# A change to a kernel

A Trainium2 kernel in raw Bass. Each change is traced through the code before it is run; then its result is given, and at the end why.

## The inputs

From the reference program:

~~~python
kernel_name = 'mk_adaln_ffn_d2_seqx_r8_b1fe20'
~~~

The reference program's inputs, by name, type and shape:

~~~text
x: float32 [8, 128, 512]
itok_B_3_7: int32 [8]
itok_B_1_7: int32 [8]
L0_cond_weight: float32 [8, 512, 512]
L0_ffn_weight: float32 [512, 512]
L0_ffn_bias: float32 [512]
L0_ffn_lora_A: float32 [3, 16, 512]
L0_ffn_lora_B: float32 [3, 512, 16]
L0_ffn_lora_start_indices: int32 [4]
L1_cond_weight: float32 [512, 512]
L1_cond_bias: float32 [512]
L1_cond_lora_a_weights: float32 [8, 16, 512]
L1_cond_lora_b_weights: float32 [8, 512, 16]
L1_cond_scaling_factors: float32 [8]
L1_ffn_W: float32 [512, 512]
L1_ffn_b: float32 [512]
L1_ffn_A: float32 [512, 32]
L1_ffn_Bmat: float32 [32, 512]
L1_ffn_LiMEs: float32 [8, 32]
~~~

## The kernel

This version passes the check below. Parts that the changes do not touch are left out, as marked.

~~~python
from contextlib import ExitStack
import concourse.bass as bass
from concourse import mybir
F32 = mybir.dt.float32
F32R = mybir.dt.float32r
I32 = mybir.dt.int32
ALU = mybir.AluOpType
ACT = mybir.ActivationFunctionType
AX = mybir.AxisListType
P = 128
EPS = 1e-6
GAMMA = 0.5
SOFT_TOPK_TEMP = 0.5
ALPHA = 16.0
NB, S, D = 8, 128, 512
C = D // P
NP = NB // 2
NL0, R0 = 3, 16
NL1, R1 = 8, 16
K0, K1 = NL0 * R0, NL1 * R1
R, NE = 32, 8
NS = R + 2 * NE
SCALING = ALPHA / R
EARLY = {"small": C * NS, "b1": C * K1, "b2c": C, "s": 1, "b3": 1}
AL = {"a_t": C * P, "l_t": NE}
MIDDLE = {"bias": D, "a0": C * K0, "b0": D, "b1c": C}
# ... lines 27 to 30 left out
    at = 0
# ... lines 32 to 35 left out
def build(nc, id0, ids, x, W0, W1, W23, early, al, middle, late, out):
    NW = W0.shape[0]
    ctx = ExitStack()
    with ctx:
        def sb(name, shape, dt=F32):
            return ctx.enter_context(nc.sbuf_tensor(name, shape, dt))
        def sem(name):
            return ctx.enter_context(nc.semaphore(name))
        RING = 3
        w_in = sb("w_in", [P, RING, C * D])
        w_hi = sb("w_hi", [P, 2, C, D], F32R)
        w_lo = sb("w_lo", [P, 2, C, D], F32R)
        w1_hi = sb("w1_hi", [P, C, D], F32R)
        w1_lo = sb("w1_lo", [P, C, D], F32R)
        m_hi = sb("m_hi", [P, C, D], F32R)
        m_lo = sb("m_lo", [P, C, D], F32R)
        x_in = sb("x_in", [P, NP, C, 2 * S])
        x_hi = sb("x_hi", [P, NP, C, 2 * S], F32R)
        x_lo = sb("x_lo", [P, NP, C, 2 * S], F32R)
        c0_row = sb("c0_row", [P, 2, D])
        c0_hi = sb("c0_hi", [P, 2, C, 2 * S], F32R)
        c0_lo = sb("c0_lo", [P, 2, C, 2 * S], F32R)
# ... lines 58 to 61 left out
        a0_t = sb("a0_t", [P, C, 2 * K0], F32R)
        b0_hi = sb("b0_hi", [2 * K0, D], F32R)
# ... lines 64 to 66 left out
        be_hi = sb("be_hi", [K1, D], F32R)
        be_lo = sb("be_lo", [K1, D], F32R)
        ae = sb("ae", [P, C, 2 * NS], F32R)
        bes = sb("bes", [K1, 2 * NS], F32R)
        bm_parts = sb("bm_parts", [P, D], F32R)
        l_diag = sb("l_diag", [NB * NE, NB, R])
        early_t = sb("early_t", [P, width(EARLY)])
        middle_t = sb("middle_t", [P, width(MIDDLE)])
# ... lines 75 to 83 stand in the diff
        group_f = sb("group_f", [P, 3])
        ids_f = sb("ids_f", [P, NB + NL0 + 1])
# ... lines 86 to 92 left out
        r2d = sb("r2d", [2, 2])
# ... lines 94 to 104 left out
        small = early_t[:, place(EARLY, "small")].rearrange("p (c n) -> p c n", n=NS)
        b1_t = early_t[:, place(EARLY, "b1")].rearrange("p (c k) -> p c k", k=K1)
        b2_c = early_t[:, place(EARLY, "b2c")]
        s_c = early_t[:, place(EARLY, "s")]
        b3_c = early_t[:, place(EARLY, "b3")]
        bias_all = middle_t[:, place(MIDDLE, "bias")]
        a0_f = middle_t[:, place(MIDDLE, "a0")].rearrange("p (c k) -> p c k", k=K0)
        b0_f = middle_t[0:2 * K0, place(MIDDLE, "b0")]
# ... lines 113 to 115 left out
        l_rep = late_t[0:NB * NE, place(LATE, "lr")]
        x3 = x_in[:, NP - 1].rearrange("p c s -> p (c s)")
        be_f, bes_f = x3[:, 0:D], x3[:, D:D + NS]
        ae_f = x3[:, D + NS:D + NS + C * NS].rearrange("p (c n) -> p c n", n=NS)
        x2 = x_in[:, NP - 2].rearrange("p c s -> p (c s)")
        al_t = x2[0:R, 0:width(AL)]
# ... lines 122 to 127 stand in the diff
        free = [w_in[:, n] for n in range(RING)]
        z_t = free[0][0:2 * NS, 0:NB * S]
        zr = free[0][:, NB * S:NB * (S + NS)].rearrange("p (b n) -> p b n", n=NS)
        zp = free[0][:, NB * (S + NS):NB * (S + NS + R)].rearrange("p (b r) -> p b r", r=R)
        w_tok = free[0][0:NB * NE, NB * (S + NS + R):NB * (S + NS + R) + S]
        zs = free[1][:, 0:NB * P].rearrange("p (b g r) -> p b g r", b=NB, g=4)
        z_parts = c0_hi[:, 0].rearrange("p c s -> p (c s)").rearrange("p (b s) -> p b s", b=NB)
# ... lines 135 to 146 stand in the diff
        a0_hi_done, a0_done = sem("a0_hi_done"), sem("a0_done")
        b0_hi_done, b0_done = sem("b0_hi_done"), sem("b0_done")
        a1_hi_done, a1_done = sem("a1_hi_done"), sem("a1_done")
        b1_hi_done, b1_lo_done = sem("b1_hi_done"), sem("b1_lo_done")
# ... lines 151 to 158 stand in the diff
        low0_ready, low0_hi_done, low0_lo_done = sem("low0_ready"), sem("low0_hi_done"), sem("low0_lo_done")
        low1_ready, low1_hi_done, low1_lo_done = sem("low1_ready"), sem("low1_hi_done"), sem("low1_lo_done")
        y_ready, x1_summed = sem("y_ready"), sem("x1_summed")
        x1_hi_done, x1_lo_done = sem("x1_hi_done"), sem("x1_lo_done")
        al_ready, small_done = sem("al_ready"), sem("small_done")
        small_hi_done, small_lo_done = sem("small_hi_done"), sem("small_lo_done")
        bias_ready, be_ready, smalls_ready = sem("bias_ready"), sem("be_ready"), sem("smalls_ready")
        bias_done, be_scaled, be_done, ae_saved = sem("bias_done"), sem("be_scaled"), sem("be_done"), sem("ae_saved")
        ae_ready, aet_ready, aet_saved = sem("ae_ready"), sem("aet_ready"), sem("aet_saved")
        ae_summed, ae_done, bsm_step = sem("ae_summed"), sem("ae_done"), sem("bsm_step")
        bes_saved, bes_summed, bes_done = sem("bes_saved"), sem("bes_summed"), sem("bes_done")
# ... lines 170 to 173 left out
        rb_ready, lg_step, sub_done, ex_done = sem("rb_ready"), sem("lg_step"), sem("sub_done"), sem("ex_done")
# ... lines 175 to 183 left out
        def columns(step):
            return slice(0, D) if step < NB - 1 else slice(D // 2 * (step - NB + 1), D // 2 * (step - NB + 2))
        def f32(ap):
            return ap.bitcast(F32)
        def w23_in(c, which):
            at = 2 * D * (c % 2) + D * which
            return w_in[:, c // 2, at:at + D]
        order = [0, 1, "w1"] + list(range(2, NB))
        def w_slot(b):
            n = order.index(b)
            return (n + 2) % RING, 16 * (n // RING + 1)
        def raw(b, h):
            half = C * D // 2
            return w_in[:, w_slot(b)[0], half * h:half * (h + 1)].rearrange("p (c d) -> p c d", d=D)
        def part(ap, h):
            return ap[:, 2 * h:2 * h + 2]
# ... lines 200 to 262 stand in the diff
                sp.dma_start(out[b][:, at], out_sb[:, b % 4, at]).then_inc(out_stored[b % 4], 16)
            for n in range(4):
# ... lines 265 to 303 stand in the diff
                                    channel_multiplier=1).then_inc(ldiag_step, 1)
            pool.wait_ge(ldiag_step, 1)
# ... lines 306 to 318 stand in the diff
                act.wait_ge(x_landed[i], 16)
                nc.scalar.copy(x_hi[:, i], x_in[:, i]).then_inc(x_hi_done, 1)
            def w_high(b, half=range(2)):
                slot, landed = w_slot(b)
                for h in half:
                    if b >= 2 and h == 0:
                        act.wait_ge(c0_ready, b - 1)
                    elif b == 1 and h == 0:
                        act.wait_ge(ae_ready, 1)
                    act.wait_ge(w_landed[slot][h], landed)
# ... lines 329 to 335 stand in the diff
            def m_high(m):
                act.wait_ge(m_ready, m + 1)
                nc.scalar.copy(m_hi[:, m], bank[m][:]).then_inc(m_hi_done, 1)
            def low0_high(i):
# ... lines 340 to 343 left out
                for j in range(2):
                    at = slice(S * j, S * (j + 1))
                    last = nc.scalar.activation(low0_hi[:, at], bank[6][0:2 * K0, at], ACT.Copy,
                                                scale=mask0[0:2 * K0, 2 * i + j:2 * i + j + 1])
                last.then_inc(low0_hi_done, 1)
            def low1_high(i):
                act.wait_ge(low1_ready, i + 1)
                for j in range(2):
                    b = 2 * i + j
                    last = nc.scalar.activation(low1_hi[:, b], bank[7][:, S * j:S * (j + 1)], ACT.Copy,
# ... lines 354 to 359 stand in the diff
                    act.wait_ge(c0t_ready, b - 1)
                act.wait_ge(c0_ready, b + 1)
                nc.scalar.copy(c0_row[:, b % 2], bank[b % 2][:]).then_inc(c0_saved, 1)
            def c0_high(b):
                if b >= 4:
                    act.wait_ge(y_ready, 2 * (b // 2 - 1))
                act.wait_ge(c0t_ready, b + 1)
                nc.scalar.copy(tok(c0_hi[:, (b // 2) % 2], b),
                               bank[2 + b % 2][:].rearrange("p (c s) -> p c s", s=S)).then_inc(c0t_hi_done, 1)
# ... lines 369 to 410 stand in the diff
            nc.scalar.copy(bes[:, 0:NS], bes_f).then_inc(bes_saved, 1)
            act.wait_ge(ae_summed, 1)
            nc.scalar.copy(ae[:, :, 0:NS], ae_f).then_inc(ae_saved, 1)
            nc.scalar.copy(bm_parts[:], bm4).then_inc(bm_hi_done, 1)
            for i in range(1, NP):
# ... lines 416 to 440 left out
            nc.scalar.activation(gate[:], gate[:], ACT.Exp, scale=-1.0 / SOFT_TOPK_TEMP).then_inc(gate_exp, 1)
            act.wait_ge(zp_hi_done, 1)
            hi2 = f32(zp_hi[:]).unsqueeze(2).to_broadcast([P, NB, 2, R])
            nc.scalar.copy(zs[:, :, 0:2, :], hi2).then_inc(zs_hi_done, 1)
            act.wait_ge(zst_ready, 1)
            nc.scalar.copy(z_parts[:, 0:4], bank[4][:].rearrange("p (b s) -> p b s", s=S)).then_inc(zst_saved, 1)
            act.wait_ge(zst_ready, 2)
# ... lines 448 to 461 stand in the diff
                dve.wait_ge(c0t_hi_done, b + 1)
                nc.vector.tensor_tensor(tok(c0_lo[:, (b // 2) % 2], b),
                                        bank[2 + b % 2][:].rearrange("p (c s) -> p c s", s=S),
                                        f32(tok(c0_hi[:, (b // 2) % 2], b)), ALU.subtract).then_inc(c0t_lo_done, 1)
            def low0_low(i):
# ... lines 467 to 469 left out
                for j in range(2):
                    at = slice(S * j, S * (j + 1))
                    last = nc.vector.scalar_tensor_tensor(low0_lo[:, at], bank[6][0:2 * K0, at],
                                                          mask0[0:2 * K0, 2 * i + j:2 * i + j + 1],
                                                          f32(low0_hi[:, at]), ALU.mult, ALU.subtract)
                last.then_inc(low0_lo_done, 1)
            def low1_low(i):
                dve.wait_ge(low1_hi_done, i + 1)
                for j in range(2):
                    b = 2 * i + j
                    last = nc.vector.scalar_tensor_tensor(low1_lo[:, b], bank[7][:, S * j:S * (j + 1)],
                                                          mask1[:, b:b + 1], f32(low1_hi[:, b]),
                                                          ALU.mult, ALU.subtract)
                last.then_inc(low1_lo_done, 1)
            def small_saved(i):
                dve.wait_ge(zt_ready, i + 1)
                nc.vector.tensor_scalar(z_t[:, 2 * S * i:2 * S * (i + 1)],
                                        bank[ZT_BANK[i]][0:2 * NS, 0:2 * S],
                                        bias_small[:, 0:1], None, ALU.add).then_inc(zt_saved, 1)
            def m_low(m):
# ... lines 490 to 500 stand in the diff
                    y = bank[4 + h][:, 2 * S * (m % 2):2 * S * (m % 2 + 1)]
                    last = nc.vector.scalar_tensor_tensor(x_in[:, i, m], y, bias1_c[:, m:m + 1], x_in[:, i, m],
                                                          ALU.add, ALU.add)
                last.then_inc(x1_summed, 1)
            steps = [0]
            def masks():
                def step(ins):
                    steps[0] += 1
                    ins.then_inc(mask_step, 1)
                dve.wait_ge(iota_done, 1)
                step(nc.vector.tensor_copy(part_f[:], iota_i[:, 0:1]))
                step(nc.vector.tensor_copy(batch_f[:], iota_i[:, 1:1 + NB]))
                dve.wait_ge(ids_landed, 16)
                step(nc.vector.tensor_copy(ids_f[:], ids_i[:]))
                step(nc.vector.tensor_scalar(iota_i[:, 0:1], iota_i[:, 0:1], 4, None, ALU.logical_shift_right))
                dve.wait_ge(mask_step, steps[0])
                step(nc.vector.tensor_copy(group_f[:, 0:1], iota_i[:, 0:1]))
                step(nc.vector.tensor_scalar(group_f[:, 1:2], part_f[:], float(K0), float(-NL0), ALU.is_ge, ALU.mult))
                starts_f = ids_f[:, NB:]
                step(nc.vector.tensor_tensor(started[:], starts_f.unsqueeze(1).to_broadcast([P, NB, NL0 + 1]),
                                             batch_f[:].unsqueeze(2).to_broadcast([P, NB, NL0 + 1]), ALU.is_le))
                dve.wait_ge(mask_step, steps[0])
                step(nc.vector.tensor_reduce(seg_f[:], started[:], AX.X, ALU.add))
                step(nc.vector.scalar_tensor_tensor(group_f[:, 2:3], group_f[:, 0:1], 2.0, group_f[:, 1:2],
                                                    ALU.add, ALU.add))
                dve.wait_ge(mask_step, steps[0])
                nc.vector.tensor_scalar(mask0[:], seg_f[:], group_f[:, 2:3], None, ALU.is_equal)
# ... lines 528 to 561 stand in the diff
            nc.vector.tensor_reduce(bias_small[:], bank[4][0:2 * NS, 2 * NS:2 * NS + 2], AX.X,
                                    ALU.add).then_inc(bsm_step, 1)
# ... lines 564 to 590 stand in the diff
                    dve.wait_ge(bm_hi_done, 1)
                    for a in (1, 3):
                        at = slice(R * a, R * (a + 1))
# ... lines 594 to 602 stand in the diff
                                            ALU.subtract).then_inc(bes_done, 1)
                    dve.wait_ge(ae_saved, 2)
# ... lines 605 to 611 stand in the diff
            low0_low(NP - 1)
            low1_low(NP - 2)
            x1_sum(NP - 1, 0)
            x1_sum(NP - 1, 1)
            def small_sum(h):
                dve.wait_ge(zr_ready, h + 1)
                ps = bank[ZR_BANK[h]][:, 0:4 * 2 * NS].rearrange("p (b n) -> p b n", n=2 * NS)
                nc.vector.tensor_copy(zr[:, 4 * h:4 * h + 4], ps[:, :, 0:NS]).then_inc(zr_step, 1)
# ... lines 620 to 626 stand in the diff
            small_saved(3)
            small_sum(1)
            dve.wait_ge(zr_done, 2)
            nc.vector.tensor_reduce(top[:], zr[:, :, R:NS].rearrange("p b (g e) -> p g b e", g=2), AX.XY, ALU.max,
# ... lines 631 to 639 left out
            nc.vector.tensor_scalar(r2d[:], ident[0:2, 0:2], r2[:, 0:1], GAMMA, ALU.mult, ALU.mult).then_inc(r_done, 1)
            dve.wait_ge(rb_ready, 1)
            nc.vector.tensor_copy(r_b[:], bank[4][:, S:S + 2]).then_inc(lg_step, 1)
            dve.wait_ge(lg_step, 1)
            nc.vector.tensor_scalar(lgd[:], zr[:, :, R + NE:NS], r_b[:, 1:2], None, ALU.mult).then_inc(lg_step, 1)
            dve.wait_ge(lg_step, 2)
            nc.vector.scalar_tensor_tensor(lg[:], zr[:, :, R:R + NE], r_b[:, 0:1], lgd[:], ALU.mult,
                                           ALU.add).then_inc(lg_step, 1)
# ... lines 648 to 701 left out
        def _(pe):
            mm = nc.tensor.matmul
            def product(o, parts, start=True, stop=True):
                for n, (st, mv) in enumerate(parts):
                    ins = mm(o, st, mv, start=start and n == 0, stop=stop and n == len(parts) - 1)
                return ins
            def three(hi, lo, mhi, mlo):
                return [(hi, mhi), (hi, mlo), (lo, mhi)]
            def wide(o, at, parts):
                for n, (st, mv) in enumerate(parts):
                    ins = mm(o[:, at:at + mv.shape[-1]], st, mv, start=n == 0, stop=n == len(parts) - 1)
                return ins
            def layer_a(b):
                i = b // 2
                if b >= 2:
                    pe.wait_ge(c0_saved, b - 1)
                else:
                    pe.wait_ge(m_lo_done, b + 1)
                pe.wait_ge(x_hi_done, i + 1)
# ... lines 721 to 727 stand in the diff
                    last = product(bank[b % 2][:], parts, start=h == 0, stop=h == 1)
                last.then_inc(c0_ready, 1)
            def turn_c0(b):
                pe.wait_ge(c0_saved, b + 1)
                if b >= 2:
                    pe.wait_ge(c0t_lo_done, b - 1)
                elif b == 1:
                    pe.wait_ge(m_lo_done, C)
                else:
                    pe.wait_ge(ae_summed, 1)
                for c in range(C):
                    last = nc.tensor.transpose(bank[2 + b % 2][:, S * c:S * (c + 1)], chunk(c0_row[:, b % 2], c),
                                               ident[:])
                last.then_inc(c0t_ready, 1)
            def low0(i):
# ... lines 743 to 748 left out
                parts = []
                for c in range(C):
                    parts += [(a0_t[:, c], c0_hi[:, i % 2, c]), (a0_t[:, c], c0_lo[:, i % 2, c])]
                product(bank[6][0:2 * K0, 0:2 * S], parts).then_inc(low0_ready, 1)
            def layer_b(i, h):
                if i >= 1:
# ... lines 755 to 762 stand in the diff
                else:
                    pe.wait_ge(ae_saved, 1)
                for m in (2 * h, 2 * h + 1):
                    o = bank[4 + h][:, 2 * S * (m % 2):2 * S * (m % 2 + 1)]
                    parts = []
# ... lines 768 to 772 left out
                    last = product(o, three(chunk(b0_hi[:], m), chunk(b0_lo[:], m), low0_hi[:], low0_lo[:]),
                                   start=False)
                last.then_inc(y_ready, 1)
            def low1(i):
                pe.wait_ge(x1_lo_done, 2 * i + 2)
                if i >= 1:
                    pe.wait_ge(low1_lo_done, i)
                else:
                    pe.wait_ge(a1_done, 1)
                    pe.wait_ge(be_scaled, 1)
                parts = []
                for c in range(C):
                    parts += three(a1_hi[:, c], a1_lo[:, c], x_hi[:, i, c], x_lo[:, i, c])
                product(bank[7][:, 0:2 * S], parts).then_inc(low1_ready, 1)
            def m_chunk(c):
                pe.wait_ge(w2_hi_done, c + 1)
                pe.wait_ge(w3_hi_done, c + 1)
                for m in range(C):
                    mm(bank[m][:], chunk(w_hi[:, 1, c], m), w1_hi[:, c], start=c == 0, stop=False)
                pe.wait_ge(w3_lo_done, c + 1)
                for m in range(C):
                    mm(bank[m][:], chunk(w_hi[:, 1, c], m), w1_lo[:, c], start=False, stop=False)
# ... lines 795 to 807 stand in the diff
            pe.wait_ge(small_lo_done, 1)
            parts = []
# ... lines 810 to 834 stand in the diff
                last = nc.tensor.transpose(bank[2][:, 2 * NS * c:2 * NS * (c + 1)], chunk(ae_rows, c),
# ... lines 836 to 845 stand in the diff
                layer_b(i - 1, 0)
                turn_c0(2 * i)
                layer_a(2 * i + 1)
                layer_b(i - 1, 1)
                turn_c0(2 * i + 1)
            def small_outputs(i):
                parts = []
# ... lines 853 to 856 left out
                product(bank[ZT_BANK[i]][0:2 * NS, 0:2 * S], parts).then_inc(zt_ready, 1)
            def turn_small(i):
# ... lines 859 to 863 left out
                if i % 2 == 1:
                    last.then_inc(zr_ready, 1)
# ... lines 866 to 886 left out
            pe.wait_ge(x1_summed, 2 * NP - 1)
            small_outputs(2)
            pe.wait_ge(low0_lo_done, NP)
            turn_small(0)
            turn_small(1)
            pe.wait_ge(be_done, 1)
# ... lines 893 to 895 left out
            pe.wait_ge(x1_summed, 2 * NP)
# ... lines 897 to 903 left out
            nc.tensor.transpose(bank[4][0:2, 0:S], top[:], ident[:]).then_inc(topt_ready, 1)
# ... lines 905 to 911 stand in the diff
            nc.tensor.transpose(bank[5][0:NB * NE, 0:S], wgt[:].rearrange("p b e -> p (b e)"),
                                ident[:]).then_inc(wt_ready, 1)
# ... lines 914 to 921 left out
            for b in range(NB):
                last = nc.tensor.transpose(bank[4 + b // 4][:, S * (b % 4):S * (b % 4 + 1)],
                                           zs[:, b].rearrange("p g r -> p (g r)"), ident[:])
                if b % 4 == 3:
                    last.then_inc(zst_ready, 1)
# ... lines 927 to 936 left out
ZR_BANK = [6, 2]
OUT_BANK = [0, 1, 3, 2, 7, 6, 0, 1, 3]
# ... lines 939 to 955 left out
    small = np.zeros((P, C, NS), np.float32)
# ... lines 957 to 961 left out
    ids = np.concatenate([v["itok_B_1_7"], v["L0_ffn_lora_start_indices"]]).astype(np.int32)
# ... lines 963 to 988 left out
~~~

## The check

Each version is built for the chip and then run in the instruction-level simulator with its race detector on. The run must end, and the outputs must be finite and agree with the reference within bounds. A version can fail by a data race, a semaphore race, a deadlock, NaN or inf, wrong values, a read of memory that it has not written, or a refusal by the build. The simulator fills memory that was never written with NaN and refuses most reads of bytes that still belong to an earlier tile.

## Change 1, to the kernel above

~~~diff
--- before.py
+++ after.py
@@ -75,9 +75,11 @@
         late_t = sb("late_t", [P, width(LATE)])
         bias_small = sb("bias_small", [2 * NS, 1])
         b2_parts = sb("b2_parts", [P, C, 2], F32R)
+        warm = sb("warm", [P, D], mybir.dt.bfloat16)
         ident = sb("ident", [P, P])
         ident_r = sb("ident_r", [P, P], F32R)
-        ones2 = sb("ones2", [2, P])
+        ones_f = sb("ones_f", [P, P])
+        ones_r = sb("ones_r", [P, P], F32R)
         ids_i = sb("ids_i", [P, NB + NL0 + 1], I32)
         iota_i = sb("iota_i", [P, 1 + NB], I32)
         part_f = sb("part_f", [P, 1])
@@ -122,6 +124,9 @@
         a_t = al_t[:, place(AL, "a_t")].rearrange("p (c k) -> p c k", k=P)
         l_t = al_t[:, place(AL, "l_t")]
         ae_rows = c0_row[0:2 * NS, 1]
+        bw = c0_row[:, 0]
+        bw_hi = c0_lo[:, 0, 0:2].rearrange("p c s -> p (c s)")
+        bw_lo = c0_lo[:, 0, 2:4].rearrange("p c s -> p (c s)")
         b1_hi = c0_hi[:, 1, 0:2].rearrange("p c s -> p (c s)").rearrange("p (c k) -> p c k", k=K1)
         b1_lo = c0_hi[:, 1, 2:4].rearrange("p c s -> p (c s)").rearrange("p (c k) -> p c k", k=K1)
         small_parts = c0_hi[:, 0, :, 0:2 * NS]
@@ -135,12 +140,15 @@
         out_sb = free[2].rearrange("p (n d) -> p n d", d=D)
         bank = [ctx.enter_context(nc.psum_tensor(f"bank{n}", [P, D], F32)) for n in range(8)]
         w23_landed = [sem(f"w23_landed{c}") for c in range(C)]
+        w2_0_landed = sem("w2_0_landed")
         w_landed = [[sem(f"w_landed{n}_{h}") for h in range(2)] for n in range(RING)]
         x_landed = [sem(f"x_landed{i}") for i in range(NP)]
         early_landed, al_landed, ids_landed = sem("early_landed"), sem("al_landed"), sem("ids_landed")
         middle_landed, late_landed = sem("middle_landed"), sem("late_landed")
         out_stored = [sem(f"out_stored{n}") for n in range(4)]
         ident_zero, ident_done, iota_done = sem("ident_zero"), sem("ident_done"), sem("iota_done")
+        warm_done, ones_r_done = sem("warm_done"), sem("ones_r_done")
+        bw_step, bw_hi_done, bw_lo_done = sem("bw_step"), sem("bw_hi_done"), sem("bw_lo_done")
         ones_done, ldiag_step = sem("ones_done"), sem("ldiag_step")
         ident_r_done, bm_hi_done, bm_done = sem("ident_r_done"), sem("bm_hi_done"), sem("bm_done")
         mask_step, masks_done = sem("mask_step"), sem("masks_done")
@@ -151,8 +159,8 @@
         b2_hi_done, b2_lo_done = sem("b2_hi_done"), sem("b2_lo_done")
         w2_hi_done, w2_lo_done = sem("w2_hi_done"), sem("w2_lo_done")
         w3_hi_done, w3_lo_done = sem("w3_hi_done"), sem("w3_lo_done")
-        w_hi_done, w_lo0_done, w_lo1_done = sem("w_hi_done"), sem("w_lo0_done"), sem("w_lo1_done")
-        w1_hi_done, w1_lo0_done, w1_lo1_done = sem("w1_hi_done"), sem("w1_lo0_done"), sem("w1_lo1_done")
+        w_hi_done, w_lo_done = sem("w_hi_done"), sem("w_lo_done")
+        w1_hi_done, w1_lo_done = sem("w1_hi_done"), sem("w1_lo_done")
         x_hi_done, x_lo_done = sem("x_hi_done"), sem("x_lo_done")
         c0_ready, c0_saved = sem("c0_ready"), sem("c0_saved")
         c0t_ready, c0t_hi_done, c0t_lo_done = sem("c0t_ready"), sem("c0t_hi_done"), sem("c0t_lo_done")
@@ -200,63 +208,32 @@
         block = ctx.enter_context(nc.Block())
         @block.sync
         def _(sp):
-            which = {}
-            def read_ids(batches):
-                for b in batches:
-                    which[b] = sp.value_load(id0[0:1, b:b + 1], min_val=0, max_val=NW - 1)
             def load_x(i):
                 sp.dma_start(x_in[:, i].rearrange("p c s -> p (c s)"), x[i]).then_inc(x_landed[i], 16)
-            def load_w(b):
-                slot = w_slot(b)[0]
-                n = order.index(b)
-                if n in (1, 2):
-                    sp.wait_ge(w2_lo_done, 2 * n)
-                    sp.wait_ge(w3_lo_done, 2 * n)
-                elif n >= 3 and order[n - 3] == "w1":
-                    sp.wait_ge(w1_hi_done, 2)
-                    sp.wait_ge(w1_lo0_done, 1)
-                    sp.wait_ge(w1_lo1_done, 1)
-                elif n >= 3:
-                    sp.wait_ge(w_hi_done, 2 * order[n - 3] + 2)
-                    sp.wait_ge(w_lo0_done, order[n - 3] + 1)
-                    sp.wait_ge(w_lo1_done, order[n - 3] + 1)
-                half = C * D // 2
-                for h in range(2):
-                    dst = w_in[:, slot, half * h:half * (h + 1)]
-                    if b == "w1":
-                        sp.dma_start(dst, W1[:, half * h:half * (h + 1)]).then_inc(w_landed[slot][h], 16)
-                    else:
-                        src = W0[bass.ds(which[b], 1), :, half * h:half * (h + 1)]
-                        sp.dma_start(dst.unsqueeze(1), src.rearrange("w p n -> p w n")).then_inc(w_landed[slot][h], 16)
             for c in range(C):
                 at = 2 * D * (c % 2)
-                sp.dma_start(w_in[:, c // 2, at:at + 2 * D], W23[c]).then_inc(w23_landed[c], 16)
-            sp.dma_start(al_t, al).then_inc(al_landed, 16)
-            sp.dma_start(early_t[:], early).then_inc(early_landed, 16)
-            sp.dma_start(ids_i[:], ids).then_inc(ids_landed, 16)
+                if c == 0:
+                    sp.dma_start(w_in[:, 0, D:2 * D], W23[0][:, D:2 * D]).then_inc(w23_landed[0], 16)
+                    sp.dma_start(w_in[:, 0, 0:D], W23[0][:, 0:D]).then_inc(w2_0_landed, 16)
+                else:
+                    sp.dma_start(w_in[:, c // 2, at:at + 2 * D], W23[c]).then_inc(w23_landed[c], 16)
             load_x(0)
-            read_ids((0, 1))
-            load_w(0)
-            load_w(1)
-            load_w("w1")
+            slot, half = w_slot("w1")[0], C * D // 2
+            sp.wait_ge(w2_lo_done, 4)
+            sp.wait_ge(w3_lo_done, 4)
+            sp.wait_ge(bw_step, 4)
+            for h in range(2):
+                sp.dma_start(w_in[:, slot, half * h:half * (h + 1)],
+                             W1[:, half * h:half * (h + 1)]).then_inc(w_landed[slot][h], 16)
             sp.dma_start(middle_t[:], middle).then_inc(middle_landed, 16)
             load_x(1)
-            read_ids((2, 3))
-            load_w(2)
             sp.dma_start(late_t[:], late).then_inc(late_landed, 16)
-            load_w(3)
-            read_ids((4, 5))
-            load_w(4)
             sp.wait_ge(al_ready, 1)
             load_x(2)
-            read_ids((6, 7))
-            load_w(5)
             sp.wait_ge(be_done, 1)
             sp.wait_ge(bes_done, 1)
             sp.wait_ge(ae_done, 1)
             load_x(3)
-            load_w(6)
-            load_w(7)
             for step in range(NB + 1):
                 b, at = min(step, NB - 1), columns(step)
                 sp.wait_ge(out_done, step + 1)
@@ -265,39 +242,38 @@
                 sp.wait_ge(out_stored[n], 32 if n < 3 else 48)
         @block.gpsimd
         def _(pool):
+            def load_w(b):
+                which = pool.value_load(id0[0:1, b:b + 1], min_val=0, max_val=NW - 1)
+                slot = w_slot(b)[0]
+                n = order.index(b)
+                if n == 1:
+                    pool.wait_ge(w2_lo_done, 2)
+                    pool.wait_ge(w3_lo_done, 2)
+                    pool.wait_ge(bw_step, 2)
+                elif n >= 3 and order[n - 3] == "w1":
+                    pool.wait_ge(w1_hi_done, 2)
+                    pool.wait_ge(w1_lo_done, 2)
+                elif n >= 3:
+                    pool.wait_ge(w_hi_done, 2 * order[n - 3] + 2)
+                    pool.wait_ge(w_lo_done, 2 * order[n - 3] + 2)
+                half = C * D // 2
+                for h in range(2):
+                    dst = w_in[:, slot, half * h:half * (h + 1)]
+                    src = W0[bass.ds(which, 1), :, half * h:half * (h + 1)]
+                    pool.dma_start(dst.unsqueeze(1), src.rearrange("w p n -> p w n")).then_inc(w_landed[slot][h], 16)
+            pool.dma_start(ids_i[:], ids).then_inc(ids_landed, 16)
+            pool.dma_start(al_t, al).then_inc(al_landed, 16)
+            pool.dma_start(early_t[:], early).then_inc(early_landed, 16)
+            nc.gpsimd.iota(iota_i[:, 0:1], [[0, 1]], base=0, channel_multiplier=1)
+            nc.gpsimd.iota(iota_i[:, 1:1 + NB], [[1, NB]], base=0, channel_multiplier=0).then_inc(iota_done, 1)
+            load_w(0)
             nc.gpsimd.memset(ident[:], 0.0).then_inc(ident_zero, 1)
             pool.wait_ge(ident_zero, 1)
             nc.gpsimd.affine_select(out=ident[:], in_=ident[:], compare_op=ALU.not_equal, fill=1.0, base=0,
                                     pattern=[[-1, P]], channel_multiplier=1).then_inc(ident_done, 1)
-            nc.gpsimd.memset(ones2[:], 1.0).then_inc(ones_done, 1)
-            nc.gpsimd.iota(iota_i[:, 0:1], [[0, 1]], base=0, channel_multiplier=1)
-            nc.gpsimd.iota(iota_i[:, 1:1 + NB], [[1, NB]], base=0, channel_multiplier=0).then_inc(iota_done, 1)
-            def x_low(i):
-                pool.wait_ge(x_hi_done, i + 1)
-                nc.gpsimd.tensor_tensor(x_lo[:, i], x_in[:, i], f32(x_hi[:, i]), ALU.subtract).then_inc(x_lo_done, 1)
-            def x1_low(i, h):
-                pool.wait_ge(x1_hi_done, 2 * i + h + 1)
-                nc.gpsimd.tensor_tensor(part(x_lo[:, i], h), part(x_in[:, i], h), f32(part(x_hi[:, i], h)),
-                                        ALU.subtract).then_inc(x1_lo_done, 1)
-            def w_low(b):
-                if b >= 2:
-                    pool.wait_ge(c0_ready, b - 1)
-                elif b == 1:
-                    pool.wait_ge(ae_ready, 1)
-                pool.wait_ge(w_hi_done, 2 * b + 2)
-                nc.gpsimd.tensor_tensor(part(w_lo[:, b % 2], 1), raw(b, 1), f32(part(w_hi[:, b % 2], 1)),
-                                        ALU.subtract).then_inc(w_lo1_done, 1)
-            x_low(0)
-            w_low(0)
-            w_low(1)
-            pool.wait_ge(bias_ready, 1)
-            pool.wait_ge(w1_hi_done, 2)
-            nc.gpsimd.tensor_tensor(part(w1_lo[:], 1), raw("w1", 1), f32(part(w1_hi[:], 1)),
-                                    ALU.subtract).then_inc(w1_lo1_done, 1)
-            x_low(1)
-            w_low(2)
-            pool.wait_ge(be_scaled, 2)
-            nc.gpsimd.tensor_tensor(be_lo[:], be_f, f32(be_hi[:]), ALU.subtract).then_inc(be_done, 1)
+            nc.gpsimd.memset(ones_f[:], 1.0).then_inc(ones_done, 1)
+            load_w(1)
+            load_w(2)
             pool.wait_ge(late_landed, 16)
             nc.gpsimd.affine_select(out=l_diag[:], in_=l_rep.unsqueeze(1).to_broadcast([NB * NE, NB, R]),
                                     compare_op=ALU.is_ge, fill=0.0, base=0, pattern=[[-NE, NB], [0, R]],
@@ -306,13 +282,8 @@
             nc.gpsimd.affine_select(out=l_diag[:], in_=l_diag[:], compare_op=ALU.is_ge, fill=0.0,
                                     base=NE - 1, pattern=[[NE, NB], [0, R]],
                                     channel_multiplier=-1).then_inc(ldiag_step, 1)
-            for i in range(1, NP):
-                w_low(2 * i + 1)
-                if i + 1 < NP:
-                    x_low(i + 1)
-                    w_low(2 * i + 2)
-                x1_low(i - 1, 0)
-                x1_low(i - 1, 1)
+            for b in range(3, NB):
+                load_w(b)
         @block.scalar
         def _(act):
             def x_high(i):
@@ -329,7 +300,7 @@
                     nc.scalar.copy(part(w_hi[:, b % 2], h), raw(b, h)).then_inc(w_hi_done, 1)
             def w1_high():
                 slot, landed = w_slot("w1")
-                act.wait_ge(bias_ready, 1)
+                act.wait_ge(be_ready, 1)
                 for h in range(2):
                     act.wait_ge(w_landed[slot][h], landed)
                     nc.scalar.copy(part(w1_hi[:], h), raw("w1", h)).then_inc(w1_hi_done, 1)
@@ -354,6 +325,8 @@
                                                 scale=mask1[:, b:b + 1])
                 last.then_inc(low1_hi_done, 1)
             def save_c0(b):
+                if b == 0:
+                    act.wait_ge(bw_lo_done, 1)
                 if b == 1:
                     act.wait_ge(aet_ready, 1)
                 if b >= 2:
@@ -369,42 +342,46 @@
             def x1_high(i, h):
                 act.wait_ge(x1_summed, 2 * i + h + 1)
                 nc.scalar.copy(part(x_hi[:, i], h), part(x_in[:, i], h)).then_inc(x1_hi_done, 1)
-            act.wait_ge(ident_done, 1)
-            nc.scalar.copy(ident_r[:], ident[:]).then_inc(ident_r_done, 1)
             for c in range(C):
                 act.wait_ge(w23_landed[c], 16)
                 nc.scalar.copy(w1_hi[:, c], w23_in(c, 1)).then_inc(w3_hi_done, 1)
-                nc.scalar.copy(w_hi[:, 1, c], w23_in(c, 0)).then_inc(w2_hi_done, 1)
-            act.wait_ge(early_landed, 16)
+                if c >= 1:
+                    nc.scalar.copy(w_hi[:, 1, c], w23_in(c, 0)).then_inc(w2_hi_done, 1)
+                if c == 1:
+                    act.wait_ge(early_landed, 16)
+                    act.wait_ge(al_ready, 1)
+                    nc.scalar.copy(small[:, :, R + NE:NS],
+                                   bank[4][:, 0:C * NE].rearrange("p (c e) -> p c e", e=NE)).then_inc(small_done, 1)
+                    act.wait_ge(small_done, 1)
+                    nc.scalar.copy(small_parts[:, :, 0:NS], small).then_inc(small_hi_done, 1)
             nc.scalar.copy(b1_hi, b1_t).then_inc(b1_hi_done, 1)
-            act.wait_ge(al_ready, 1)
-            nc.scalar.copy(small[:, :, R + NE:NS],
-                           bank[4][:, 0:C * NE].rearrange("p (c e) -> p c e", e=NE)).then_inc(small_done, 1)
-            act.wait_ge(small_done, 1)
-            nc.scalar.copy(small_parts[:, :, 0:NS], small).then_inc(small_hi_done, 1)
+            act.wait_ge(ident_done, 1)
+            nc.scalar.copy(ident_r[:], ident[:]).then_inc(ident_r_done, 1)
             x_high(0)
             w_high(0)
+            act.wait_ge(bw_step, 4)
+            nc.scalar.copy(bw_hi, bw).then_inc(bw_hi_done, 1)
             for m in range(C):
                 m_high(m)
             w_high(1)
             act.wait_ge(ae_ready, 1)
             nc.scalar.copy(ae_rows, bank[5][0:2 * NS, :]).then_inc(ae_saved, 1)
+            save_c0(0)
             act.wait_ge(be_ready, 1)
             nc.scalar.activation(be_f, bank[7][:], ACT.Copy, scale=s_c).then_inc(be_scaled, 1)
             act.wait_ge(be_scaled, 1)
             nc.scalar.copy(be_hi[:], be_f).then_inc(be_scaled, 1)
-            w1_high()
-            act.wait_ge(smalls_ready, 1)
-            nc.scalar.activation(bes_f, bank[4][:, 0:NS], ACT.Copy, scale=s_c).then_inc(bes_saved, 1)
-            x_high(1)
-            act.wait_ge(middle_landed, 16)
-            nc.scalar.copy(a0_t[:, :, 0:K0], a0_f).then_inc(a0_hi_done, 1)
-            save_c0(0)
-            nc.scalar.copy(b0_hi[:], b0_f).then_inc(b0_hi_done, 1)
             w_high(2)
             save_c0(1)
             c0_high(0)
+            act.wait_ge(smalls_ready, 1)
+            nc.scalar.activation(bes_f, bank[4][:, 0:NS], ACT.Copy, scale=s_c).then_inc(bes_saved, 1)
+            w1_high()
+            act.wait_ge(middle_landed, 16)
+            nc.scalar.copy(a0_t[:, :, 0:K0], a0_f).then_inc(a0_hi_done, 1)
             c0_high(1)
+            x_high(1)
+            nc.scalar.copy(b0_hi[:], b0_f).then_inc(b0_hi_done, 1)
             act.wait_ge(late_landed, 16)
             nc.scalar.copy(a1_hi[:], a1_f).then_inc(a1_hi_done, 1)
             act.wait_ge(bes_summed, 1)
@@ -448,14 +425,18 @@
             nc.scalar.copy(z_parts[:, 4:8], bank[5][:].rearrange("p (b s) -> p b s", s=S)).then_inc(zst_saved, 1)
         @block.vector
         def _(dve):
+            def x_low(i):
+                dve.wait_ge(x_hi_done, i + 1)
+                nc.vector.tensor_tensor(x_lo[:, i], x_in[:, i], f32(x_hi[:, i]), ALU.subtract).then_inc(x_lo_done, 1)
             def w_low(b):
                 if b >= 2:
                     dve.wait_ge(c0_ready, b - 1)
                 elif b == 1:
                     dve.wait_ge(ae_ready, 1)
-                dve.wait_ge(w_hi_done, 2 * b + 1)
-                nc.vector.tensor_tensor(part(w_lo[:, b % 2], 0), raw(b, 0), f32(part(w_hi[:, b % 2], 0)),
-                                        ALU.subtract).then_inc(w_lo0_done, 1)
+                for h in range(2):
+                    dve.wait_ge(w_hi_done, 2 * b + h + 1)
+                    nc.vector.tensor_tensor(part(w_lo[:, b % 2], h), raw(b, h), f32(part(w_hi[:, b % 2], h)),
+                                            ALU.subtract).then_inc(w_lo_done, 1)
             def c0_low(b):
                 if b >= 4:
                     dve.wait_ge(y_ready, 2 * (b // 2 - 1))
@@ -490,11 +471,10 @@
                 dve.wait_ge(m_hi_done, m + 1)
                 nc.vector.tensor_tensor(m_lo[:, m], bank[m][:], f32(m_hi[:, m]),
                                         ALU.subtract).then_inc(m_lo_done, 1)
-            def x1_low(i):
-                for h in range(2):
-                    dve.wait_ge(x1_hi_done, 2 * i + h + 1)
-                    nc.vector.tensor_tensor(part(x_lo[:, i], h), part(x_in[:, i], h), f32(part(x_hi[:, i], h)),
-                                            ALU.subtract).then_inc(x1_lo_done, 1)
+            def x1_low(i, h):
+                dve.wait_ge(x1_hi_done, 2 * i + h + 1)
+                nc.vector.tensor_tensor(part(x_lo[:, i], h), part(x_in[:, i], h), f32(part(x_hi[:, i], h)),
+                                        ALU.subtract).then_inc(x1_lo_done, 1)
             def x1_sum(i, h):
                 dve.wait_ge(y_ready, 2 * i + h + 1)
                 for m in (2 * h, 2 * h + 1):
@@ -528,34 +508,54 @@
                 nc.vector.tensor_scalar(mask1[:], ids_f[:, 0:NB], group_f[:, 0:1], None,
                                         ALU.is_equal).then_inc(masks_done, 1)
                 dve.wait_ge(masks_done, 1)
+            nc.vector.memset(warm[:], 0.0).then_inc(warm_done, 1)
+            masks()
             for c in range(C):
+                if c == 0:
+                    dve.wait_ge(w2_0_landed, 16)
+                    nc.vector.tensor_copy(w_hi[:, 1, 0], w23_in(0, 0)).then_inc(w2_hi_done, 1)
                 dve.wait_ge(w3_hi_done, c + 1)
                 nc.vector.tensor_tensor(w1_lo[:, c], w23_in(c, 1), f32(w1_hi[:, c]),
                                         ALU.subtract).then_inc(w3_lo_done, 1)
                 dve.wait_ge(w2_hi_done, c + 1)
                 nc.vector.tensor_tensor(w_lo[:, 1, c], w23_in(c, 0), f32(w_hi[:, 1, c]),
                                         ALU.subtract).then_inc(w2_lo_done, 1)
-            dve.wait_ge(early_landed, 16)
+                dve.wait_ge(early_landed, 16)
+                if c == 0:
+                    nc.vector.tensor_scalar(bw, w23_in(c, 1), b2_c[:, c:c + 1], None, ALU.mult).then_inc(bw_step, 1)
+                else:
+                    dve.wait_ge(bw_step, c)
+                    nc.vector.scalar_tensor_tensor(bw, w23_in(c, 1), b2_c[:, c:c + 1], bw, ALU.mult,
+                                                   ALU.add).then_inc(bw_step, 1)
+                if c == 1:
+                    dve.wait_ge(small_hi_done, 1)
+                    nc.vector.tensor_tensor(small_parts[:, :, NS:2 * NS], small, f32(small_parts[:, :, 0:NS]),
+                                            ALU.subtract).then_inc(small_lo_done, 1)
             nc.vector.tensor_copy(b2_parts[:, :, 0], b2_c).then_inc(b2_hi_done, 1)
             dve.wait_ge(b2_hi_done, 1)
             nc.vector.tensor_tensor(b2_parts[:, :, 1], b2_c, f32(b2_parts[:, :, 0]),
                                     ALU.subtract).then_inc(b2_lo_done, 1)
             dve.wait_ge(b1_hi_done, 1)
             nc.vector.tensor_tensor(b1_lo, b1_t, f32(b1_hi), ALU.subtract).then_inc(b1_lo_done, 1)
-            dve.wait_ge(small_hi_done, 1)
-            nc.vector.tensor_tensor(small_parts[:, :, NS:2 * NS], small, f32(small_parts[:, :, 0:NS]),
-                                    ALU.subtract).then_inc(small_lo_done, 1)
-            masks()
+            dve.wait_ge(ones_done, 1)
+            nc.vector.tensor_copy(ones_r[:], ones_f[:]).then_inc(ones_r_done, 1)
+            x_low(0)
             w_low(0)
+            dve.wait_ge(bw_hi_done, 1)
+            nc.vector.tensor_tensor(bw_lo, bw, f32(bw_hi), ALU.subtract).then_inc(bw_lo_done, 1)
             for m in range(C):
                 m_low(m)
             w_low(1)
             dve.wait_ge(bias_ready, 1)
             dve.wait_ge(middle_landed, 16)
             nc.vector.tensor_tensor(bias_all, bank[6][:], bias_all, ALU.add).then_inc(bias_done, 1)
-            dve.wait_ge(w1_hi_done, 1)
-            nc.vector.tensor_tensor(part(w1_lo[:], 0), raw("w1", 0), f32(part(w1_hi[:], 0)),
-                                    ALU.subtract).then_inc(w1_lo0_done, 1)
+            dve.wait_ge(aet_ready, 1)
+            aet = bank[2][:, 0:2 * C * NS].rearrange("p (c n) -> p c n", n=2 * NS)
+            nc.vector.tensor_copy(ae_f, aet[:, :, 0:NS]).then_inc(aet_saved, 1)
+            dve.wait_ge(aet_saved, 1)
+            nc.vector.tensor_tensor(ae_f, aet[:, :, NS:], ae_f, ALU.add).then_inc(ae_summed, 1)
+            w_low(2)
+            c0_low(0)
             dve.wait_ge(bes_saved, 1)
             nc.vector.scalar_tensor_tensor(bes_f, bank[4][:, NS:2 * NS], s_c, bes_f, ALU.mult,
                                            ALU.add).then_inc(bes_summed, 1)
@@ -564,27 +564,25 @@
             dve.wait_ge(bsm_step, 1)
             nc.vector.tensor_tensor(bias_small[R:R + NE], bias_small[R:R + NE], b3_c[R:R + NE],
                                     ALU.add).then_inc(bsm_step, 1)
+            for h in range(2):
+                dve.wait_ge(w1_hi_done, h + 1)
+                nc.vector.tensor_tensor(part(w1_lo[:], h), raw("w1", h), f32(part(w1_hi[:], h)),
+                                        ALU.subtract).then_inc(w1_lo_done, 1)
             dve.wait_ge(a0_hi_done, 1)
             nc.vector.tensor_tensor(a0_t[:, :, K0:2 * K0], a0_f, f32(a0_t[:, :, 0:K0]),
                                     ALU.subtract).then_inc(a0_done, 1)
-            dve.wait_ge(aet_ready, 1)
-            aet = bank[2][:, 0:2 * C * NS].rearrange("p (c n) -> p c n", n=2 * NS)
-            nc.vector.tensor_copy(ae_f, aet[:, :, 0:NS]).then_inc(aet_saved, 1)
-            dve.wait_ge(aet_saved, 1)
-            nc.vector.tensor_tensor(ae_f, aet[:, :, NS:], ae_f, ALU.add).then_inc(ae_summed, 1)
+            c0_low(1)
+            x_low(1)
             dve.wait_ge(b0_hi_done, 1)
             nc.vector.tensor_tensor(b0_lo[:], b0_f, f32(b0_hi[:]), ALU.subtract).then_inc(b0_done, 1)
-            w_low(2)
-            c0_low(0)
-            c0_low(1)
             for i in range(1, NP):
-                if i >= 2:
-                    w_low(2 * i + 1)
+                w_low(2 * i + 1)
                 low0_low(i - 1)
                 if i == 1:
-                    w_low(2 * i + 1)
                     dve.wait_ge(a1_hi_done, 1)
                     nc.vector.tensor_tensor(a1_lo[:], a1_f, f32(a1_hi[:]), ALU.subtract).then_inc(a1_done, 1)
+                    dve.wait_ge(be_scaled, 2)
+                    nc.vector.tensor_tensor(be_lo[:], be_f, f32(be_hi[:]), ALU.subtract).then_inc(be_done, 1)
                 if i >= 2:
                     low1_low(i - 2)
                 if i == 2:
@@ -594,9 +592,9 @@
                         nc.vector.tensor_tensor(bm_parts[at], bm4[at], f32(bm_parts[at]),
                                                 ALU.subtract).then_inc(bm_done, 1)
                 x1_sum(i - 1, 0)
+                c0_low(2 * i)
                 if i + 1 < NP:
                     w_low(2 * i + 2)
-                c0_low(2 * i)
                 if i == 1:
                     dve.wait_ge(bes_saved, 2)
                     nc.vector.tensor_tensor(bes[:, NS:2 * NS], bes_f, f32(bes[:, 0:NS]),
@@ -605,7 +603,11 @@
                     nc.vector.tensor_tensor(ae[:, :, NS:2 * NS], ae_f, f32(ae[:, :, 0:NS]),
                                             ALU.subtract).then_inc(ae_done, 1)
                 x1_sum(i - 1, 1)
+                x1_low(i - 1, 0)
+                if i + 1 < NP:
+                    x_low(i + 1)
                 c0_low(2 * i + 1)
+                x1_low(i - 1, 1)
             dve.wait_ge(bsm_step, 2)
             small_saved(0)
             small_saved(1)
@@ -620,7 +622,8 @@
                 dve.wait_ge(zr_step, h + 1)
                 nc.vector.tensor_tensor(zr[:, 4 * h:4 * h + 4], ps[:, :, NS:2 * NS], zr[:, 4 * h:4 * h + 4],
                                         ALU.add).then_inc(zr_done, 1)
-            x1_low(NP - 1)
+            x1_low(NP - 1, 0)
+            x1_low(NP - 1, 1)
             small_saved(2)
             low1_low(NP - 1)
             small_sum(0)
@@ -721,7 +724,7 @@
                 pe.wait_ge(x_lo_done, i + 1)
                 for h in range(2):
                     pe.wait_ge(w_hi_done, 2 * b + h + 1)
-                    pe.wait_ge((w_lo0_done, w_lo1_done)[h], b + 1)
+                    pe.wait_ge(w_lo_done, 2 * b + h + 1)
                     parts = []
                     for c in (2 * h, 2 * h + 1):
                         parts += three(tok(x_hi[:, i, c], b), tok(x_lo[:, i, c], b), w_hi[:, b % 2, c], w_lo[:, b % 2, c])
@@ -755,8 +758,7 @@
                     pe.wait_ge(x1_summed, 2 * (i - 1) + h + 1)
                 elif h == 0:
                     pe.wait_ge(w1_hi_done, 2)
-                    pe.wait_ge(w1_lo0_done, 1)
-                    pe.wait_ge(w1_lo1_done, 1)
+                    pe.wait_ge(w1_lo_done, 2)
                     pe.wait_ge(bes_summed, 1)
                     pe.wait_ge(bsm_step, 1)
                     pe.wait_ge(b0_done, 1)
@@ -795,13 +797,16 @@
                 pe.wait_ge(w2_lo_done, c + 1)
                 for m in range(C):
                     mm(bank[m][:], chunk(w_lo[:, 1, c], m), w1_hi[:, c], start=False, stop=False)
-            for c in range(C - 1):
+            pe.wait_ge(warm_done, 1)
+            for _ in range(8):
+                mm(bank[5][:], warm[:, 0:P], warm[:], start=True, stop=True)
+            for c in range(C):
                 m_chunk(c)
-            pe.wait_ge(al_landed, 16)
-            for c in range(C):
-                last = mm(bank[4][:, NE * c:NE * (c + 1)], a_t[:, c], l_t, start=True, stop=True)
-            last.then_inc(al_ready, 1)
-            m_chunk(C - 1)
+                if c == 0:
+                    pe.wait_ge(al_landed, 16)
+                    for k in range(C):
+                        last = mm(bank[4][:, NE * k:NE * (k + 1)], a_t[:, k], l_t, start=True, stop=True)
+                    last.then_inc(al_ready, 1)
             pe.wait_ge(ident_r_done, 1)
             for m in range(C):
                 mm(chunk(bank[m][:], m), ident_r[:], ident_r[:], start=False, stop=True).then_inc(m_ready, 1)
@@ -810,25 +815,15 @@
             for c in range(C):
                 parts += [(small_parts[:, c], w_hi[:, 1, c]), (small_parts[:, c], w_lo[:, 1, c])]
             product(bank[5][0:2 * NS, :], parts).then_inc(ae_ready, 1)
+            layer_a(0)
+            pe.wait_ge(bw_lo_done, 1)
+            pe.wait_ge(ones_r_done, 1)
+            product(bank[6][:], [(ones_r[:], bw_hi), (ones_r[:], bw_lo)]).then_inc(bias_ready, 1)
             pe.wait_ge(b1_lo_done, 1)
             parts = []
             for c in range(C):
                 parts += three(b1_hi[:, c], b1_lo[:, c], w1_hi[:, c], w1_lo[:, c])
             product(bank[7][:], parts).then_inc(be_ready, 1)
-            pe.wait_ge(b2_lo_done, 1)
-            parts = []
-            for c in range(C):
-                hi, lo = (b2_parts[:, c, k:k + 1].to_broadcast([P, P]) for k in (0, 1))
-                parts += three(hi, lo, w1_hi[:, c], w1_lo[:, c])
-            product(bank[6][:], parts).then_inc(bias_ready, 1)
-            pe.wait_ge(small_done, 1)
-            parts = []
-            for c in range(C):
-                parts += [(b1_hi[:, c], small_parts[:, c]), (b1_lo[:, c], small_parts[:, c, 0:NS])]
-            wide(bank[4], 0, parts)
-            product(bank[4][0:2 * NS, 2 * NS:2 * NS + 2],
-                    [(small_parts[:, c], b2_parts[:, c]) for c in range(C)]).then_inc(smalls_ready, 1)
-            layer_a(0)
             pe.wait_ge(ae_saved, 1)
             pe.wait_ge(m_lo_done, 3)
             for c in range(C):
@@ -836,10 +831,19 @@
                                            ident[0:2 * NS, 0:2 * NS])
             last.then_inc(aet_ready, 1)
             layer_a(1)
+            pe.wait_ge(small_done, 1)
+            pe.wait_ge(b2_lo_done, 1)
+            parts = []
+            for c in range(C):
+                parts += [(b1_hi[:, c], small_parts[:, c]), (b1_lo[:, c], small_parts[:, c, 0:NS])]
+            wide(bank[4], 0, parts)
+            product(bank[4][0:2 * NS, 2 * NS:2 * NS + 2],
+                    [(small_parts[:, c], b2_parts[:, c]) for c in range(C)]).then_inc(smalls_ready, 1)
             turn_c0(0)
-            turn_c0(1)
             for i in range(1, NP):
                 layer_a(2 * i)
+                if i == 1:
+                    turn_c0(1)
                 low0(i - 1)
                 if i >= 2:
                     low1(i - 2)
@@ -905,7 +909,7 @@
             second_layer(1, range(3, C))
             pe.wait_ge(r_done, 1)
             pe.wait_ge(ones_done, 1)
-            mm(bank[4][:, S:S + 2], ones2[:], r2d[:], start=True, stop=True).then_inc(rb_ready, 1)
+            mm(bank[4][:, S:S + 2], ones_f[0:2], r2d[:], start=True, stop=True).then_inc(rb_ready, 1)
             second_layer(2)
             second_layer(3)
             pe.wait_ge(wgt_done, 1)
~~~

### Trace

1. Hunks in order.
 - Buffers: adds `warm` (bf16), `ones_f`, `ones_r`; drops `ones2`.
 - Views: `bw` is `c0_row[:, 0]`; `bw_hi`/`bw_lo` are `c0_lo[:, 0]`.
 - Semaphores: adds `w2_0_landed`, `warm_done`, `ones_r_done`, `bw_*`; merges the `w_lo0/w_lo1` and `w1_lo0/w1_lo1` pairs.
 - SP: loses the W0, `al`, `early` and `ids` loads; splits chunk 0 of W23 in two DMAs.
 - Pool: issues W0, `ids`, `al`, `early`; loses every subtract.
 - ACT: `w1_high` gated by `be_ready`; chunk 0 of W2 no longer copied; small parts move to c == 1; `save_c0(0)` earlier; `x_high(1)` moves after `c0_high(1)`.
 - DVE: takes all low parts, copies W2 chunk 0, builds `bw`, moves `masks()` first.
 - PE: warm matmuls on bank 5, `al` product after chunk 0, bias from `ones_r`, `layer_a(0)` earlier, smalls after `layer_a(1)`, `turn_c0(1)` after `layer_a(2)`.

2. Warm matmuls. `nc.vector.memset(warm[:], 0.0).then_inc(warm_done, 1)` writes all [128, 512]; PE waits `warm_done, 1`. Stationary is 128 columns, moving 512, output one bank of fp32. Bank 5 is next written by the `ae` product with its own start, on the same engine, whose matmuls finish in program order. Closed.

3. W2 chunk 0. Who increments `w2_hi_done`? DVE at c == 0: `nc.vector.tensor_copy(w_hi[:, 1, 0], w23_in(0, 0)).then_inc(w2_hi_done, 1)`, after `w2_0_landed, 16`. ACT for c = 1, 2, 3: `nc.scalar.copy(w_hi[:, 1, c], ...).then_inc(w2_hi_done, 1)`. Before the change all four came from ACT, in order. Now two engines share the count.

4. Is ACT's c = 1 increment ordered after DVE's? ACT runs: wait `w23_landed[0]`, copy W3 chunk 0; wait `w23_landed[1]`, copy W3 chunk 1, copy W2 chunk 1 with the increment. The waits `early_landed` and `al_ready` come after that increment. Nothing on ACT's path mentions `w2_0_landed` or any DVE semaphore. DVE must first finish `masks()`, which waits on `iota_done` and `ids_landed` from the Pool queue. The Trainium skill, "DMA: Bandwidth & Descriptors", says only the full completion count shows landing. So either increment can be the first.

5. Which waits does this reach? PE in `m_chunk(0)`: `pe.wait_ge(w2_hi_done, c + 1)` is a wait for 1, then `w3_hi_done` 1, then a matmul with stationary `w_hi[:, 1, 0]`. `w3_lo_done` is waited for only after that first group. If ACT's increment supplies the 1, the matmul reads `w_hi[:, 1, 0]` before DVE writes it. DVE's own `dve.wait_ge(w2_hi_done, 1)` is also satisfiable by ACT's increment while its copy is in flight; the skill's Vector page says a same-engine read after write needs the semaphore. Waits 2, 3 and 4 are safer: ACT's c = 2 copy sits behind `al_ready`, which follows `m_chunk(0)`. The wait for 1 is met by different increments, with no line closing it.

6. Other shared semaphores. `w_landed[1]`: W1 from SP brings 16; b = 4 (n = 5) from Pool waits `w1_hi_done, 2` and `w1_lo_done, 2`, so it is ordered. `w_lo_done`, `x_lo_done` and `x1_lo_done` have only DVE now.

7. Slot reuse. Slot 0 holds chunks 0 and 1; `load_w(1)` waits `w2_lo_done` 2, `w3_lo_done` 2, `bw_step` 2. Slot 1 waits for 4 of each. Slot 2 is fresh for b = 0. b = 2 (n = 3) reuses slot 2 after `w_hi_done` 2 and `w_lo_done` 2. All closed.

8. `bw`: the sum of W3 chunk times `b2_c` over four chunks, waits `bw_step` c. `save_c0(0)` overwrites `c0_row[:, 0]` after `bw_lo_done, 1`, and ACT waits for `ae_saved`'s predecessor chain only on its own bytes (`c0_row` row 1). PE reads `bw_hi`/`bw_lo` for bank 6 before `turn_c0(0)`, whose `c0t_ready` gates `c0_low(0)`. `ones_r` comes from `ones_f` after `ones_done`. `ones_f[0:2]` matches `r2d`'s two partitions. Sound.

9. `w1_high` overwrites W3 parts after `be_ready`. PE reads W3 last in the `be` product; the bias no longer reads it. DVE's `bw` reads raw slots, not `w1_hi`. Closed.

10. ACT against PE around step i = 1. PE: `turn_c0(0)`, then `layer_a(2)`, then `turn_c0(1)`. `layer_a(2)` has i = 1 and `pe.wait_ge(x_hi_done, i + 1)`, a wait for 2. ACT increments `x_hi_done` once per `x_high`; `x_high(0)` gives 1. The second is `x_high(1)`, now after `c0_high(1)`, which does `act.wait_ge(c0t_ready, b + 1)`, a wait for 2. `c0t_ready` is 1 after `turn_c0(0)`; the second comes from `turn_c0(1)`, behind `layer_a(2)`. PE needs ACT, ACT needs PE: a closed cycle.

11. Does DVE or another engine break it? No other line increments `x_hi_done` or `c0t_ready`. DVE also has `c0_low(1)` before `x_low(1)`, so it stalls too. This hang is reached on every schedule that gets so far.

12. Ranking. Two faults stand. The `w2_hi_done` count of 1 is met at the first weight chunk, at the start of the run; that the two increments are unordered holds on every schedule, although the harmful interleaving is only possible. The PE/ACT cycle is certain but lies much later, after `ae`, `be` and `c0` products. A race detector that judges ordering should object at the first, before the run can stall; if it tolerates a count fed by two engines, the run ends in the hang. The forecast is a failure, by semaphore race first, with deadlock the close second.

Verdict before the run: it fails with a semaphore race (chance of passing: 2 in 100).

### Result

The version failed with a semaphore race.

~~~text
SemaphoreRace: DVE (I-535) waits for semaphore $149 w2_hi_done >= 1, which can be met by DVE (I-531) (incremented it to 1) and also by Activation (I-314) (incremented it to 2): on hardware the wait may pass after either.
~~~

## Trying a fix

Steps 4 and 5 found it: `w2_hi_done >= 1` on DVE (I-535) may count DVE's I-531 or Activation's I-314, which nothing orders. Activation must see DVE's increment before adding its own. Step 10's `layer_a(2)`/`c0_high(1)` cycle needs mending too, including `x_low(1)`.

~~~diff
--- before.py
+++ after.py
@@ -347,4 +347,5 @@
                 nc.scalar.copy(w1_hi[:, c], w23_in(c, 1)).then_inc(w3_hi_done, 1)
                 if c >= 1:
+                    act.wait_ge(w2_hi_done, c)
                     nc.scalar.copy(w_hi[:, 1, c], w23_in(c, 0)).then_inc(w2_hi_done, 1)
                 if c == 1:
@@ -380,6 +381,6 @@
             act.wait_ge(middle_landed, 16)
             nc.scalar.copy(a0_t[:, :, 0:K0], a0_f).then_inc(a0_hi_done, 1)
+            x_high(1)
             c0_high(1)
-            x_high(1)
             nc.scalar.copy(b0_hi[:], b0_f).then_inc(b0_hi_done, 1)
             act.wait_ge(late_landed, 16)
@@ -572,6 +573,6 @@
             nc.vector.tensor_tensor(a0_t[:, :, K0:2 * K0], a0_f, f32(a0_t[:, :, 0:K0]),
                                     ALU.subtract).then_inc(a0_done, 1)
+            x_low(1)
             c0_low(1)
-            x_low(1)
             dve.wait_ge(b0_hi_done, 1)
             nc.vector.tensor_tensor(b0_lo[:], b0_f, f32(b0_hi[:]), ALU.subtract).then_inc(b0_done, 1)
~~~

ACT's increment to 2 now follows DVE's increment to 1, so the wait for 1 has one source; DVE's copy needs nothing from ACT, so no cycle arises. `x_high(1)` and `x_low(1)` now precede the waits that need `turn_c0(1)`, so `layer_a(2)` can start. The printed order then runs through step i = 1. The remaining risk is ACT's left-out loop against DVE's new order. Chance of passing: 77 in 100.

The patched version stopped with an error in the simulator.

~~~text
RuntimeError: Attempt to update semaphore #107 w_landed1_0 in software dma but it must start at 0 and instead its value is 16
~~~

### A second try, on top of the first

The first fault is gone: the earlier SemaphoreRace did not recur, and the run reached a fault it hid. The message names `w_landed1_0`, that is `w_landed[1][0]`, at 16 when a software DMA first updates it. SP's W1 load supplies those 16. `order` puts "w1" at n = 2 and batch 4 at n = 5, both in slot 1; the change moved `load_w` to Pool, so batch 4 updates the same semaphore by software DMA. Step 6 checked only the order. `w_landed[1][1]` has the same slip; slots 0 and 2 are filled by Pool alone. W1 needs its own pair of semaphores, which keeps it on SP. Slot 1 then counts one load fewer: 16 for n = 5 and 32 for n = 8.

~~~diff
--- before.py
+++ after.py
@@ -143,4 +143,5 @@
         w2_0_landed = sem("w2_0_landed")
         w_landed = [[sem(f"w_landed{n}_{h}") for h in range(2)] for n in range(RING)]
+        w1_landed = [sem(f"w1_landed{h}") for h in range(2)]
         x_landed = [sem(f"x_landed{i}") for i in range(NP)]
         early_landed, al_landed, ids_landed = sem("early_landed"), sem("al_landed"), sem("ids_landed")
@@ -200,5 +201,5 @@
         def w_slot(b):
             n = order.index(b)
-            return (n + 2) % RING, 16 * (n // RING + 1)
+            return (n + 2) % RING, 16 * (n // RING + (n % RING != 2))
         def raw(b, h):
             half = C * D // 2
@@ -225,5 +226,5 @@
             for h in range(2):
                 sp.dma_start(w_in[:, slot, half * h:half * (h + 1)],
-                             W1[:, half * h:half * (h + 1)]).then_inc(w_landed[slot][h], 16)
+                             W1[:, half * h:half * (h + 1)]).then_inc(w1_landed[h], 16)
             sp.dma_start(middle_t[:], middle).then_inc(middle_landed, 16)
             load_x(1)
@@ -300,8 +301,7 @@
                     nc.scalar.copy(part(w_hi[:, b % 2], h), raw(b, h)).then_inc(w_hi_done, 1)
             def w1_high():
-                slot, landed = w_slot("w1")
                 act.wait_ge(be_ready, 1)
                 for h in range(2):
-                    act.wait_ge(w_landed[slot][h], landed)
+                    act.wait_ge(w1_landed[h], 16)
                     nc.scalar.copy(part(w1_hi[:], h), raw("w1", h)).then_inc(w1_hi_done, 1)
             def m_high(m):
~~~

Every semaphore in `w_landed` is now updated by Pool alone and starts at 0. Batches 4 and 7 wait in slot 1 for 16 and 32, while slots 0 and 2 keep their counts. W1 is awaited at 16 per half. Two semaphores are added to the budget, which the printed names leave room for. The left-out ACT loop and any fault later than `load_w(4)` remain the risk. Chance of passing: 77 in 100.

The patched version passed the check.

The pass confirms that the three mends together suffice: the order on `w2_hi_done`, the moved `x_high(1)` and `x_low(1)`, and W1's own semaphores; no run tested one alone, and nothing was run on a chip. The patch cures, but ACT's chunk 1 copy of W2 now waits for DVE's chunk 0. "Slots 0 and 2 are filled by Pool alone" holds only for `w_landed`: SP loads W23 into `w_in[:, 0]`.

## Why change 1 failed

The rule behind the first message: an increment that a wait does not count is safe if it is ordered after the wait, or after the increments that the wait counted. ACT's increment for chunk 1 was ordered after neither. In the passing kernel ACT made all four increments in queue order.

The hidden fault has another rule, given by the second message: a semaphore must be 0 when a software DMA first updates it. The Trainium skill's page "DMA: Bandwidth & Descriptors" asks for a dedicated semaphore that is 0 at its first DMA use; here that first use was SP's load, so the message's rule is the one that was broken. Before the change SP issued both W1 and the W0 batches, so no software DMA met a used count.

A chip could be harmed by the first fault. `m_chunk(0)` held the same wait for 1, and ACT's increment could let PE read `w_hi[:, 1, 0]` before DVE wrote it (not run; the message names only the DVE wait).

The trace in hindsight. The forecast was right, by the right cause: steps 3 to 5 decided it.

Step 5 is too broad in one claim: "a same-engine read after write needs the semaphore". The Vector page reports that AWS's compiler treats it so, but it also lists three measured remedies, one of them an intervening DVE op, and the `w1_lo` subtract is such an op here. The PE read carries the harm.

Step 6 called `w_landed[1]` ordered, which is true, but did not ask whether a software DMA may take over a semaphore that SP had already raised. The first try's run stopped on that.

Step 12's "the run ends in the hang" is false for the same reason. `load_w(4)` waits for `w1_hi_done` and `w1_lo_done` at 2, and ACT and DVE reach both before `c0_high(1)` and `c0_low(1)`. Nothing that Pool waits for up to there lies behind the cycle, so Pool would have met the refusal even with the other engines stuck.

Step 10's cycle holds on a recount. The patched version lacks it: `x_high(1)` and `x_low(1)` now precede `c0_high(1)` and `c0_low(1)`. The failing run stopped at the race, so the hang was not run.

To carry over. When one of several copies or loads that increment a shared counting semaphore moves to another engine, check for each wait value whether the other engine's increments can reach it first, look at every engine that waits on it, and check that a semaphore given to a software DMA is still 0 at its first such use.
